# A change to a kernel

A Trainium2 kernel in Tile. Each change is traced through the code before it is run; then its result is given, and at the end why.

## The kernel

This version passes the check below.

~~~python
import math
from contextlib import ExitStack
import concourse.bass as bass
import concourse.tile as tile
from concourse import mybir
from concourse._compat import with_exitstack
from concourse.masks import make_identity
F32 = mybir.dt.float32
I32 = mybir.dt.int32
U32 = mybir.dt.uint32
AF = mybir.ActivationFunctionType
ALU = mybir.AluOpType
AX = mybir.AxisListType
PSUM = bass.MemoryType.PSUM
ENGINES = (
    mybir.EngineType.PE, mybir.EngineType.Activation, mybir.EngineType.DVE,
    mybir.EngineType.Pool, mybir.EngineType.SP,
)
P = 128
LN_EPS = 1e-5
GUESS = 0.375**0.2
GUESS_BITS = 0x5F3759DF + round(math.log2(GUESS) * 2**23)
HEAD_DIM = 16
@with_exitstack
def kernel_body(
    ctx: ExitStack,
    tc: tile.TileContext,
    x: bass.AP,
    wqk: bass.AP,
    wv: bass.AP,
    wu: bass.AP,
    wo: bass.AP,
    cols: bass.AP,
    bv: bass.AP,
    bo: bass.AP,
    gate: bass.AP,
    w0: bass.AP,
    w1: bass.AP,
    w2: bass.AP,
    out: bass.AP,
):
    nc = tc.nc
    B, N, E = x.shape
    NE, _, M = w0.shape
    NT = N // P
    EC = E // P
    MC = M // P
    HPC = P // HEAD_DIM
    T = B * N
    TOPK = 2
    FULL = T * TOPK // P
    USUAL = FULL - NE // 2
    EARLY = 2 * N * TOPK // P - NE + 1
    SURE = T * TOPK // P - NE + 1
    REG = T + P
    ROW = E + 4
    OW = MC * E
    const = ctx.enter_context(tc.tile_pool(name="const", bufs=1))
    xpool = ctx.enter_context(tc.tile_pool(name="x", bufs=B))
    carry = ctx.enter_context(tc.tile_pool(name="carry", bufs=2))
    work = ctx.enter_context(tc.tile_pool(name="work", bufs=2))
    small = ctx.enter_context(tc.tile_pool(name="small", bufs=2))
    blk = ctx.enter_context(tc.tile_pool(name="blk", bufs=4))
    dram = ctx.enter_context(tc.tile_pool(name="dram", bufs=1, space=bass.MemoryType.DRAM))
    psum = ctx.enter_context(tc.tile_pool(name="psum", bufs=8, space=PSUM))
    SLOT = NT * E
    AT = {"kT": 0, "tok": 3, "feat": 9, "uT": 12, "kv": 15}
    COUNT = {"kT": 3, "tok": 6, "feat": 3, "uT": 3, "kv": 3}
    arena = const.tile([P, 16, SLOT], F32, name="arena")
    turns = dict.fromkeys(AT, 0)
    def att(tag):
        i = turns[tag] % COUNT[tag]
        turns[tag] += 1
        if tag == "kv":
            return arena[:, AT[tag], bass.ts(i, E)]
        return arena[:, AT[tag] + i, :]
    xg = dram.tile([NE * REG + P, ROW], F32, name="xg")
    y = dram.tile([T + P, E], F32, name="y")
    def load(name, src):
        t = const.tile(list(src.shape), F32, tag=name, name=name)
        nc.sync.dma_start(out=t, in_=src)
        return t
    def load_x(b):
        t = xpool.tile([P, NT, E], F32, tag="x", name=f"x_{b}")
        nc.sync.dma_start(out=t, in_=x[b].rearrange("(t p) e -> p t e", p=P))
        return t
    xs = [load_x(0)]
    wqk_sb = load("wqk", wqk.rearrange("(c p) h -> p c h", p=P))
    cols_sb = load("cols", cols)
    wv_sb = load("wv", wv.rearrange("(c p) h -> p c h", p=P))
    xs.append(load_x(1))
    bv_sb = load("bv", bv.partition_broadcast(P))
    wu_sb = load("wu", wu.rearrange("(c p) h -> p c h", p=P))
    xs.append(load_x(2))
    bo_sb = load("bo", bo.partition_broadcast(P))
    wo_sb = load("wo", wo.rearrange("(c p) h -> p c h", p=P))
    gate_sb = load("gate", gate.rearrange("(c p) e -> p c e", p=P))
    for b in range(3, B):
        xs.append(load_x(b))
    hw_sb = [const.tile([P, NE * OW], F32, name=f"w{i}_sb") for i in range(2)]
    for e in range(NE):
        for i, src in enumerate((w0, w1)):
            nc.sync.dma_start(
                out=hw_sb[i][:, bass.ts(e, OW)].rearrange("p (c m) -> p c m", c=EC),
                in_=src[e].rearrange("(c p) m -> p c m", p=P),
            )
    w2_sb = arena[:, 0:NE, :].rearrange("p e w -> p (e w)")
    staging = [arena[:, 12 + i, :] for i in range(4)]
    def load_w2():
        for e in range(NE):
            nc.sync.dma_start(
                out=arena[:, e, :].rearrange("p (c d) -> p c d", c=MC),
                in_=w2[e].rearrange("(c p) d -> p c d", p=P),
            )
    ident = const.tile([P, P], F32)
    make_identity(nc, ident)
    head_mask = const.tile([P, HPC, HEAD_DIM], F32)
    nc.gpsimd.memset(head_mask, 1.0)
    nc.gpsimd.affine_select(
        out=head_mask, in_=head_mask, compare_op=ALU.is_ge, fill=0.0, base=0,
        pattern=[[-HEAD_DIM, HPC], [0, HEAD_DIM]], channel_multiplier=1,
    )
    nc.gpsimd.affine_select(
        out=head_mask, in_=head_mask, compare_op=ALU.is_ge, fill=0.0, base=HEAD_DIM - 1,
        pattern=[[HEAD_DIM, HPC], [0, HEAD_DIM]], channel_multiplier=-1,
    )
    head_mask = head_mask.rearrange("p h d -> p (h d)")
    upto = const.tile([P, NE, NE], F32)
    nc.gpsimd.memset(upto, 1.0)
    nc.gpsimd.affine_select(
        out=upto, in_=upto, compare_op=ALU.is_ge, fill=0.0, base=0,
        pattern=[[1, NE], [-1, NE]], channel_multiplier=0,
    )
    earlier = const.tile([P, P], F32)
    nc.gpsimd.memset(earlier, 1.0)
    nc.gpsimd.affine_select(
        out=earlier, in_=earlier, compare_op=ALU.is_ge, fill=0.0, base=-1,
        pattern=[[1, P]], channel_multiplier=-1,
    )
    ones = const.tile([P, P], F32)
    nc.gpsimd.memset(ones, 1.0)
    def counting(name, shape, pattern, base=0, per_partition=0, dtype=F32):
        t = const.tile(shape, dtype, name=name)
        nc.gpsimd.iota(
            t, pattern=pattern, base=base, channel_multiplier=per_partition,
            allow_small_or_imprecise_dtypes=True,
        )
        return t
    token_i = counting("token", [P, B * NT], [[P, B * NT]], per_partition=1, dtype=I32)
    spare_i = counting("spare", [P, 1], [[0, 1]], base=T, per_partition=1, dtype=I32)
    experts = counting("experts", [P, NE], [[1, NE]])
    spread = counting("spread", [P, NE], [[REG // P, NE]])
    region = counting("region", [P, NE], [[REG, NE]])
    ends = counting("ends", [1, NE, T // P], [[0, NE], [P, T // P]], base=P)
    ordinal = counting("ordinal", [1, FULL, NE], [[1, FULL], [0, NE]])
    rows = counting("rows", [1, FULL], [[P, FULL]])
    step = const.tile([1, NE], F32, name="step")
    nc.gpsimd.memset(step, float(NE * REG))
    done = const.tile([1, NE], F32, name="done")
    empty = const.tile([P, ROW], F32, name="empty")
    nc.gpsimd.memset(empty, 0.0)
    nc.gpsimd.tensor_copy(empty[:, E + 1 : E + 2].bitcast(I32), spare_i)
    def apart(ins, b):
        for group in ("writes", "reads"):
            tc.declare_no_dep(ins.ins, group=group, reason="other rows of xg")
        tc.add_to_no_dep_group("writes", ins.ins)
        for known in range(b):
            tc.add_to_no_dep_group(f"after {known}", ins.ins)
    apart(nc.sync.dma_start(out=xg[NE * REG : NE * REG + P, :], in_=empty), 0)
    def layernorm(dst, src, b, which):
        mv = small.tile([P, NT, 2], F32, tag="mv", name=f"mv_{which}_{b}")
        for t in range(NT):
            st = small.tile([P, 6], F32, tag="st", name=f"st_{which}_{b}_{t}")
            nc.vector.bn_stats(out=st, in_=src[:, t, :])
            nc.vector.bn_aggr(out=mv[:, t, :], in_=st)
        var = small.tile([P, NT], F32, tag="var", name=f"var_{which}_{b}")
        nc.vector.tensor_scalar(var, mv[:, :, 1], LN_EPS, None, ALU.add)
        rs = small.tile([P, NT], F32, tag="rs", name=f"rs_{which}_{b}")
        nt = small.tile([P, NT], F32, tag="nt", name=f"nt_{which}_{b}")
        nc.vector.tensor_scalar(nt.bitcast(I32), var.bitcast(I32), 1, None, ALU.arith_shift_right)
        nc.vector.tensor_scalar(
            rs.bitcast(I32), nt.bitcast(I32), -1.0, float(GUESS_BITS), ALU.mult, ALU.add
        )
        nc.vector.tensor_tensor(nt, rs, rs, ALU.mult)
        nc.vector.tensor_tensor(nt, nt, var, ALU.mult)
        nc.vector.scalar_tensor_tensor(nt, nt, -1.25 / GUESS**3, nt, ALU.add, ALU.mult)
        nc.vector.scalar_tensor_tensor(rs, nt, 1.875 / GUESS, rs, ALU.add, ALU.mult)
        nc.vector.tensor_tensor(nt, rs, rs, ALU.mult)
        nc.vector.scalar_tensor_tensor(nt, nt, -0.5, var, ALU.mult, ALU.mult)
        nc.vector.scalar_tensor_tensor(rs, nt, 1.5, rs, ALU.add, ALU.mult)
        nc.vector.scalar_tensor_tensor(nt, mv[:, :, 0], -1.0, rs, ALU.mult, ALU.mult)
        for t in range(NT):
            if t % 2:
                nc.scalar.activation(
                    dst[:, t, :], src[:, t, :], AF.Identity, bias=nt[:, t : t + 1], scale=rs[:, t : t + 1]
                )
            else:
                nc.vector.tensor_scalar(
                    dst[:, t, :], src[:, t, :], rs[:, t : t + 1], nt[:, t : t + 1], ALU.mult, ALU.add
                )
    def transposed(src, c, name):
        ps = psum.tile([P, N], F32, tag="a", name=name)
        for t in range(NT):
            nc.tensor.transpose(ps[:, bass.ts(t, P)], src[:, t, bass.ts(c, P)], ident)
        return ps
    def attention(b):
        xb = xs[b]
        xn = att("tok").rearrange("p (t e) -> p t e", t=NT)
        layernorm(xn, xb, b, "1")
        for t in range(NT):
            nc.gpsimd.tensor_tensor(xb[:, t, :], xb[:, t, :], bo_sb, ALU.add)
        yield
        xT = att("feat").rearrange("p (c n) -> p c n", c=EC)
        for c in range(EC):
            nc.scalar.copy(xT[:, c, :], transposed(xn, c, f"xTp_{b}_{c}"))
        yield
        kT = att("kT").rearrange("p (c n) -> p c n", c=EC)
        for c in range(EC):
            ps = psum.tile([P, N], F32, tag="a", name=f"qp_{b}_{c}")
            for k in range(EC):
                nc.tensor.matmul(
                    ps, lhsT=wqk_sb[:, k, bass.ts(c, P)], rhs=xT[:, k, :],
                    start=(k == 0), stop=(k == EC - 1),
                )
            ex = work.tile([P, N], F32, tag="ex", name=f"ex_{b}_{c}", bufs=4)
            nc.scalar.activation(ex, ps, AF.Exp, bias=cols_sb[:, 0, c : c + 1])
            nc.vector.tensor_scalar(ex, ex, 1.0, -1.0, ALU.min, ALU.add)
            nc.vector.scalar_tensor_tensor(
                kT[:, c, :], ps, cols_sb[:, 0, c : c + 1], ex, ALU.add, ALU.max
            )
        yield
        v = att("tok").rearrange("p (t e) -> p t e", t=NT)
        for t0 in range(0, NT, 2):
            ps = psum.tile([P, 2, E], F32, tag="a", name=f"vp_{b}_{t0}")
            for t in range(t0, t0 + 2):
                for k in range(EC):
                    nc.tensor.matmul(
                        ps[:, t - t0, :], lhsT=xT[:, k, bass.ts(t, P)], rhs=wv_sb[:, k, :],
                        start=(k == 0), stop=(k == EC - 1),
                    )
            vz = work.tile([P, 2, E], F32, tag="ex", name=f"vz_{b}_{t0}", bufs=4)
            nc.vector.tensor_tensor(
                vz, ps, bv_sb.unsqueeze(1).to_broadcast([P, 2, E]), ALU.add
            )
            nc.scalar.activation(v[:, t0 : t0 + 2, :], vz, AF.Silu)
        uT = att("uT").rearrange("p (c n) -> p c n", c=EC)
        for c in range(EC):
            ps = psum.tile([P, N], F32, tag="a", name=f"up_{b}_{c}")
            for k in range(EC):
                nc.tensor.matmul(
                    ps, lhsT=wu_sb[:, k, bass.ts(c, P)], rhs=xT[:, k, :],
                    start=(k == 0), stop=(k == EC - 1),
                )
            nc.scalar.activation(uT[:, c, :], ps, AF.Silu, bias=cols_sb[:, 1, c : c + 1])
        yield
        kn = att("tok").rearrange("p (t e) -> p t e", t=NT)
        for t0 in range(0, NT, 2):
            ps = psum.tile([P, 2, E], F32, tag="a", name=f"knp_{b}_{t0}")
            for t in range(t0, t0 + 2):
                for c in range(EC):
                    nc.tensor.transpose(
                        ps[:, t - t0, bass.ts(c, P)], kT[:, c, bass.ts(t, P)], ident
                    )
            nc.vector.tensor_copy(kn[:, t0 : t0 + 2, :], ps)
        yield
        kv = att("kv").rearrange("p (c n) -> p c n", c=EC)
        ps = psum.tile([P, EC, P], F32, tag="a", name=f"kvp_{b}")
        for c in range(EC):
            for t in range(NT):
                nc.tensor.matmul(
                    ps[:, c, :], lhsT=kn[:, t, bass.ts(c, P)], rhs=v[:, t, bass.ts(c, P)],
                    start=(t == 0), stop=(t == NT - 1),
                )
        nc.vector.tensor_tensor(
            kv, ps, head_mask.unsqueeze(1).to_broadcast([P, EC, P]), ALU.mult
        )
        yield
        o = att("tok").rearrange("p (t e) -> p t e", t=NT)
        for t0 in range(0, NT, 2):
            ps = psum.tile([P, 2, E], F32, tag="a", name=f"op_{b}_{t0}")
            for t in range(t0, t0 + 2):
                for c in range(EC):
                    nc.tensor.matmul(
                        ps[:, t - t0, bass.ts(c, P)], lhsT=kT[:, c, bass.ts(t, P)],
                        rhs=kv[:, c, :], start=True, stop=True,
                    )
            nc.scalar.copy(o[:, t0 : t0 + 2, :], ps)
        yield
        layernorm(o, o, b, "2")
        yield
        yT = att("feat").rearrange("p (c n) -> p c n", c=EC)
        for c in range(EC):
            nc.scalar.activation(
                yT[:, c, :], transposed(o, c, f"oTp_{b}_{c}"), AF.Identity,
                bias=cols_sb[:, 3, c : c + 1], scale=cols_sb[:, 2, c : c + 1],
            )
            nc.vector.tensor_tensor(yT[:, c, :], yT[:, c, :], uT[:, c, :], ALU.mult)
        yield
        x1 = xb
        for t0 in range(0, NT, 2):
            ps = psum.tile([P, 2, E], F32, tag="a", name=f"ap_{b}_{t0}")
            for t in range(t0, t0 + 2):
                for c in range(EC):
                    nc.tensor.matmul(
                        ps[:, t - t0, :], lhsT=yT[:, c, bass.ts(t, P)], rhs=wo_sb[:, c, :],
                        start=(c == 0), stop=(c == EC - 1),
                    )
            nc.vector.tensor_tensor(
                x1[:, t0 : t0 + 2, :], ps, xb[:, t0 : t0 + 2, :], ALU.add
            )
        ins = nc.scalar.dma_start(
            out=y[b * N : (b + 1) * N, :].rearrange("(t p) e -> p t e", p=P), in_=x1
        )
        tc.declare_no_dep(ins.ins, group="adds", reason="other rows of y")
        for known in range(b):
            tc.add_to_no_dep_group(f"after {known}", ins.ins)
        yield
        hn = carry.tile([P, NT, TOPK, ROW], F32, tag="hn", name=f"hn_{b}")
        for k in range(TOPK):
            nc.gpsimd.tensor_copy(
                hn[:, :, k, E + 1 : E + 2].bitcast(I32), token_i[:, b * NT : (b + 1) * NT].unsqueeze(2)
            )
            nc.gpsimd.memset(hn[:, :, k, E + 2 : ROW], 0.0)
        layernorm(hn[:, :, 0, 0:E], x1, b, "3")
        for t in range(NT):
            nc.gpsimd.tensor_copy(hn[:, t, 1, 0:E], hn[:, t, 0, 0:E])
        yield
        hT = att("feat").rearrange("p (c n) -> p c n", c=EC)
        for c in range(EC):
            nc.scalar.copy(hT[:, c, :], transposed(hn[:, :, 0, 0:E], c, f"hTp_{b}_{c}"))
        yield
        mask = small.tile([P, NT + 1, NE], F32, tag="mask", name=f"mask_{b}")
        nc.gpsimd.tensor_copy(mask[:, 0, :], state["count"])
        ps = psum.tile([P, NT, NE], F32, tag="a", name=f"lp_{b}")
        for t in range(NT):
            for k in range(EC):
                nc.tensor.matmul(
                    ps[:, t, :], lhsT=hT[:, k, bass.ts(t, P)], rhs=gate_sb[:, k, :],
                    start=(k == 0), stop=(k == EC - 1),
                )
        yield
        best = small.tile([P, NT, 8], F32, tag="best", name=f"best_{b}")
        chosen = small.tile([P, NT, 8], U32, tag="chosen", name=f"chosen_{b}")
        for t in range(NT):
            ins = nc.vector.max(best[:, t, :], ps[:, t, :])
            if b == 2:
                tc.keep_in_program_order(ins)
            nc.vector.max_index(chosen[:, t, :], best[:, t, :], ps[:, t, :])
        four = [P, NT, TOPK, NE]
        sel = small.tile(four, F32, tag="sel", name=f"sel_{b}")
        nc.vector.tensor_tensor(
            sel, chosen[:, :, 0:TOPK].unsqueeze(3).to_broadcast(four),
            experts.unsqueeze(1).unsqueeze(1).to_broadcast(four), ALU.is_equal,
        )
        nc.vector.tensor_tensor(mask[:, 1:, :], sel[:, :, 0, :], sel[:, :, 1, :], ALU.add)
        yield
        pos = psum.tile([P, NT, NE], F32, tag="a", name=f"pos_{b}")
        nc.tensor.matmul(pos, lhsT=earlier, rhs=mask[:, 1:, :], start=True, stop=False)
        for d in range(NT):
            nc.tensor.matmul(
                pos[:, d:, :], lhsT=ones, rhs=mask[:, 0 : NT - d, :], start=False, stop=(d == NT - 1)
            )
        at = small.tile(four, F32, tag="at", name=f"at_{b}")
        nc.vector.tensor_tensor(at, sel, pos.unsqueeze(2).to_broadcast(four), ALU.mult)
        idx_i = small.tile([P, NT, TOPK], I32, tag="idx_i", name=f"idx_i_{b}")
        with nc.allow_low_precision("integers below 2^24"):
            nc.vector.tensor_reduce(idx_i, at, AX.X, ALU.add)
        count = small.tile([P, NE], F32, tag="count", name=f"count_{b}")
        nc.vector.tensor_reduce(count, mask.rearrange("p t e -> p e t"), AX.X, ALU.add)
        state["count"] = count
        two = small.tile([P, NT], F32, tag="two", name=f"two_{b}")
        nc.vector.tensor_tensor(two, best[:, :, 1], best[:, :, 0], ALU.subtract)
        nc.scalar.activation(two, two, AF.Exp)
        sum_ = small.tile([P, NT], F32, tag="sum", name=f"sum_{b}")
        nc.vector.tensor_scalar(sum_, two, 1.0, None, ALU.add)
        nc.vector.reciprocal(hn[:, :, 0, E], sum_)
        nc.vector.tensor_tensor(hn[:, :, 1, E], hn[:, :, 0, E], two, ALU.mult)
        for t in range(NT):
            for k in range(TOPK):
                apart(nc.gpsimd.indirect_dma_start(
                    out=xg[:, :], out_offset=bass.IndirectOffsetOnAxis(ap=idx_i[:, t, k : k + 1], axis=0),
                    in_=hn[:, t, k, :], in_offset=None,
                    bounds_check=NE * REG - 1, oob_is_err=True,
                ), b)
    def total():
        tot = psum.tile([P, NE], F32, tag="a", name="tot")
        nc.tensor.matmul(tot, lhsT=ones, rhs=state["count"], start=True, stop=True)
        return tot
    def last_rows(tot):
        end = const.tile([1, NE], I32, name="end")
        nc.vector.tensor_copy(end, tot[0:1, :])
        first = const.tile([1, NE], I32, name="first")
        nc.vector.tensor_scalar(
            first, end, P.bit_length() - 1, P.bit_length() - 1,
            ALU.arith_shift_right, ALU.logical_shift_left,
        )
        return [(f"last_{e}", B - 1, e, first[:, e : e + 1], None) for e in range(NE)], end
    def pad(end):
        loads, starts = nc.values_load_multi_w_load_instructions(
            end, engines=[mybir.EngineType.SP], min_val=0, max_val=NE * REG,
            skip_runtime_bounds_check_because="a region's start and a count",
        )
        for ins in loads:
            tc.keep_in_program_order(ins)
        for row in starts:
            apart(nc.sync.dma_start(out=xg[bass.ds(row, P), :], in_=empty), B - 1)
    def plan(tot, n, b, name):
        vec = [1, NE]
        def tmp(shape, what):
            return small.tile(shape, F32, tag=what, name=f"{what}_{name}", bufs=1)
        c = tmp(vec, "c")
        nc.vector.tensor_tensor(c, tot[0:1, :], region[0:1], ALU.subtract)
        full = [1, NE, T // P]
        over = tmp(full, "over")
        nc.vector.tensor_tensor(
            over, c.unsqueeze(2).to_broadcast(full), ends, ALU.is_ge
        )
        new = tmp(vec, "new")
        nc.vector.tensor_reduce(new, over, AX.X, ALU.add)
        if b == B - 1:
            nc.vector.tensor_tensor(new, new, done, ALU.subtract)
        sq = tmp([1, NE, NE], "sq")
        nc.vector.tensor_tensor(
            sq, new.unsqueeze(1).to_broadcast([1, NE, NE]), upto[0:1], ALU.mult
        )
        cum = tmp(vec, "cum")
        nc.vector.tensor_reduce(cum, sq, AX.X, ALU.add)
        cumex = tmp(vec, "cumex")
        nc.vector.tensor_tensor(cumex, cum, new, ALU.subtract)
        base = tmp(vec, "base")
        if b == B - 1:
            nc.vector.tensor_tensor(base, done, cumex, ALU.subtract)
            nc.vector.scalar_tensor_tensor(base, base, float(P), region[0:1], ALU.mult, ALU.add)
        else:
            nc.vector.scalar_tensor_tensor(base, cumex, -float(P), region[0:1], ALU.mult, ALU.add)
        nc.vector.tensor_tensor(
            step[:, 0 : NE - 1], base[:, 1:NE], base[:, 0 : NE - 1], ALU.subtract
        )
        grid = [1, n, NE]
        behind = tmp(grid, "behind")
        nc.vector.tensor_tensor(
            behind, ordinal[:, 0:n, :], cum.unsqueeze(1).to_broadcast(grid), ALU.is_ge
        )
        which = tmp([1, n], "which")
        nc.vector.tensor_reduce(which, behind, AX.X, ALU.add)
        nc.vector.tensor_tensor(
            behind, behind, step.unsqueeze(1).to_broadcast(grid), ALU.mult
        )
        first = tmp([1, n], "first")
        nc.vector.tensor_reduce(first, behind, AX.X, ALU.add)
        nc.vector.scalar_tensor_tensor(
            first, first, base[:, 0:1], rows[:, 0:n], ALU.add, ALU.add
        )
        table = const.tile([1, 2, n], I32, name=f"table_{name}")
        ins = nc.vector.tensor_scalar(table[:, 0, :], first, float(NE * REG), None, ALU.min)
        tc.keep_in_program_order(ins)
        ins = nc.vector.tensor_scalar(table[:, 1, :], which, float(NE - 1), float(OW), ALU.min, ALU.mult)
        tc.keep_in_program_order(ins)
        if b == B - 1:
            state["found"] = const.tile([1, 1], I32, name="found")
            nc.vector.tensor_copy(state["found"], cum[:, NE - 1 : NE])
        else:
            nc.vector.tensor_scalar(done, cumex, -1.0, float(n), ALU.mult, ALU.add)
            nc.vector.scalar_tensor_tensor(done, done, 0.0, new, ALU.max, ALU.min)
        return [
            (f"{name}_{j}", b, None, table[0:1, 0, j : j + 1], table[0:1, 1, j : j + 1])
            for j in range(n)
        ]
    def read(entry, most, *engines):
        loads, (value,) = nc.values_load_multi_w_load_instructions(
            entry, engines=list(engines), min_val=0, max_val=most,
            skip_runtime_bounds_check_because="plan() keeps it within them",
        )
        for ins in loads:
            tc.keep_in_program_order(ins)
        return value
    def fetch(block):
        j, b, e, row, place = block
        row = read(row, NE * REG, mybir.EngineType.SP)
        g = blk.tile([P, ROW], F32, tag="g", name=f"g_{j}", bufs=8)
        ins = nc.sync.dma_start(out=g, in_=xg[bass.ds(row, P), :])
        tc.declare_no_dep(ins.ins, group=f"after {b}", reason="rows of batches up to b")
        tc.add_to_no_dep_group("reads", ins.ins)
        return block, g
    def turn(block, g):
        j, b, e, row, place = block
        ps = psum.tile([P, EC, P], F32, tag="a", name=f"gp_{j}")
        for c in range(EC):
            nc.tensor.transpose(ps[:, c, :], g[:, bass.ts(c, P)], ident)
        gT = arena[:, 8, bass.ts(state["turned"] % 4, E)].rearrange("p (c n) -> p c n", c=EC)
        state["turned"] += 1
        nc.scalar.copy(gT, ps)
        if e is not None:
            return block, [sb[:, bass.ts(e, OW)] for sb in hw_sb], g, gT
        at = read(place, (NE - 1) * OW, mybir.EngineType.Activation, mybir.EngineType.DVE)
        w = []
        for i, copy in enumerate((nc.scalar.copy, nc.vector.tensor_copy)):
            w.append(staging[state["staged"] % 4])
            state["staged"] += 1
            copy(w[i], hw_sb[i][:, bass.ds(at, OW)])
        return block, w, g, gT
    def half(i, block, w, g, gT):
        ps = psum.tile([P, MC, P], F32, tag="a", name=f"hp_{block[0]}_{i}")
        for m in range(MC):
            for k in range(EC):
                nc.tensor.matmul(
                    ps[:, m, :], lhsT=w[i][:, bass.ds(k * M + m * P, P)],
                    rhs=gT[:, k, :], start=(k == 0), stop=(k == EC - 1),
                )
        return ps
    def hidden(s, block, w, g, gT):
        ps = half(1, block, w, g, gT)
        it = work.tile([P, MC, P], F32, tag="ex", name=f"it_{block[0]}", bufs=4)
        nc.vector.tensor_tensor(it, s, ps, ALU.mult)
        return block, g, it
    def finish(block, g, it):
        j, b, e, row, place = block
        if e is not None:
            at = e * OW
        else:
            at = read(place, (NE - 1) * OW, mybir.EngineType.PE)
        ps = psum.tile([P, E], F32, tag="a", name=f"eo_{j}")
        for m in range(MC):
            nc.tensor.matmul(
                ps, lhsT=it[:, m, :], rhs=w2_sb[:, bass.ds(at + m * E, E)],
                start=(m == 0), stop=(m == MC - 1),
            )
        ys = blk.tile([P, E], F32, tag="ys", name=f"ys_{j}")
        nc.vector.tensor_scalar(ys, ps, g[:, E : E + 1], None, ALU.mult)
        full = block in held
        if full and block is held[0]:
            nc.gpsimd.dma_start(out=whole, in_=y[0:T, :])
        ins = nc.gpsimd.indirect_dma_start(
            out=whole[:, :] if full else y[:, :], out_offset=bass.IndirectOffsetOnAxis(ap=g[:, E + 1 : E + 2].bitcast(I32), axis=0),
            in_=ys, in_offset=None, bounds_check=(T if full else T + P) - 1, oob_is_err=True, compute_op=ALU.add,
        )
        if full:
            return
        tc.declare_no_dep(ins.ins, group=f"after {b}", reason="tokens of batches up to b")
        tc.add_to_no_dep_group("adds", ins.ins)
    whole = out.rearrange("b n e -> (b n) e")
    fetched, turned, made, held = [], [], [], []
    def advance(block=None):
        if block is not None:
            fetched.append(fetch(block))
        if fetched and (len(fetched) > 1 or block is None):
            turned.append(turn(*fetched.pop(0)))
        block = turned.pop(0) if turned and (len(turned) > 1 or not fetched) else None
        if block:
            s = work.tile([P, MC, P], F32, tag="s", name=f"s_{block[0][0]}")
            nc.scalar.activation(s, half(0, *block), AF.Silu)
        if made:
            finish(*made.pop(0))
        if block:
            made.append(hidden(s, *block))
    state = {"staged": 0, "turned": 0, "count": spread}
    STAGES = 15
    W2_AT = 9
    begin = [0, 4, 8, 12]
    running = [attention(b) for b in range(B)]
    ready = []
    for at in range(max(begin) + STAGES + 1):
        for b in range(B):
            if begin[b] <= at < begin[b] + STAGES:
                next(running[b], None)
        if at == begin[B - 1] + W2_AT:
            load_w2()
        if at == begin[1] + STAGES - 1:
            ready += [None] * 1 + plan(total(), EARLY, 1, "early")
        if at == begin[B - 1] + STAGES:
            tot = total()
            last, end = last_rows(tot)
        if ready:
            block = ready.pop(0)
            if block:
                advance(block)
    for block in ready:
        advance(block)
    pad(end)
    blocks = plan(tot, FULL - EARLY, B - 1, "full")
    held += blocks[: SURE - EARLY]
    rare = blocks[USUAL - EARLY :]
    for block in last + blocks[SURE - EARLY : USUAL - EARLY] + held:
        advance(block)
    while fetched or turned or made:
        advance()
    many = read(state["found"], FULL, *ENGINES)
    with tc.If(many > USUAL - EARLY):
        zero = xpool.tile([P, NT, E], F32, tag="x", name="zero")
        nc.gpsimd.memset(zero, 0.0)
        for b in range(B):
            nc.sync.dma_start(out=y[b * N : (b + 1) * N, :].rearrange("(t p) e -> p t e", p=P), in_=zero)
        for block in rare:
            advance(block)
        while fetched or turned or made:
            advance()
        for b in range(B):
            extra = xpool.tile([P, NT, E], F32, tag="x", name=f"extra_{b}")
            nc.sync.dma_start(out=extra, in_=y[b * N : (b + 1) * N, :].rearrange("(t p) e -> p t e", p=P))
            nc.gpsimd.dma_start(
                out=out[b].rearrange("(t p) e -> p t e", p=P), in_=extra, accum_op=ALU.add
            )
_OUT = ((4, 512, 256), "float32")
def kernel(**inputs):
    import numpy as _np
    import concourse.bacc as _bacc
    import concourse.tile as _tile
    from concourse import mybir as _mybir
    from concourse.bass_utils import run_bass_kernel_spmd as _run
    def given(name):
        return _np.ascontiguousarray(inputs[name])
    laid = {
        "x": given("L0_attn_x"),
        "wqk": given("L0_attn_Wqk"),
        "wv": given("L0_attn_Wv"),
        "wu": given("L0_attn_Wu"),
        "wo": given("L0_attn_Wo"),
        "cols": _np.ascontiguousarray(
            _np.stack(
                [given(n).reshape(-1, 128) for n in ("L0_attn_bqk", "L0_attn_bu", "L0_attn_ln_g", "L0_attn_ln_b")]
            ).transpose(2, 0, 1)
        ),
        "bv": given("L0_attn_bv"),
        "bo": given("L0_attn_bo"),
        "gate": given("L0_ffn_gate_kernel"),
        "w0": given("L0_ffn_w0_kernel"),
        "w1": given("L0_ffn_w1_kernel"),
        "w2": given("L0_ffn_wo_kernel"),
    }
    nc = _bacc.Bacc("TRN2", target_bir_lowering=False, num_devices=1)
    args = [
        nc.dram_tensor(f"in_{n}_dram", a.shape, _mybir.dt.from_np(a.dtype), kind="ExternalInput").ap()
        for n, a in laid.items()
    ]
    args.append(nc.dram_tensor("out_0_dram", _OUT[0], _mybir.dt.from_np(_np.dtype(_OUT[1])), kind="ExternalOutput").ap())
    with _tile.TileContext(nc) as tc:
        kernel_body(tc, *args)
    r = _run(nc, [{f"in_{n}_dram": a for n, a in laid.items()}], core_ids=[0])
    return r.results[0]["out_0_dram"]
~~~

## The check

Each version is built for the chip and then run in the instruction-level simulator with its race detector on. The run must end, and the outputs must be finite and agree with the reference within bounds. A version can fail by a data race, a semaphore race, a deadlock, NaN or inf, wrong values, a read of memory that it has not written, or a refusal by the build. The simulator fills memory that was never written with NaN and refuses most reads of bytes that still belong to an earlier tile. Tile gives a tile its slot at its first write; tiles of one tag take their slots in the order in which the code first writes them, while other ready work may be reordered; a deadlock over slots is found when the kernel is built. The race detector takes semaphore waits and drains, with what follows from them, as order. Queue order serves between TensorE's matmuls and transposes, except in the row-tile case below; on another engine it does not order a compute instruction's write after an earlier compute instruction's read, whatever the distance. It also counts as data races, when nothing orders them, two engines on one PSUM bank and 32-partition quadrant, reads included; two matmuls from different row tiles of one tiling mode into one bank and quadrant; and two Pool instructions in which different Q7 cores both read or both write the same 16 partitions, the cores being counted from each operand's start partition. A wait on an engine's compute instruction covers its earlier compute instructions. Most reads of SBUF or PSUM bytes last written under another tensor's name are refused, padding included.

## Change 1, to the kernel above

~~~diff
--- before.py
+++ after.py
@@ -21,6 +21,7 @@
 GUESS = 0.375**0.2
 GUESS_BITS = 0x5F3759DF + round(math.log2(GUESS) * 2**23)
 HEAD_DIM = 16
+HALF = 64
 @with_exitstack
 def kernel_body(
     ctx: ExitStack,
@@ -264,15 +265,21 @@
             nc.vector.tensor_copy(kn[:, t0 : t0 + 2, :], ps)
         yield
         kv = att("kv").rearrange("p (c n) -> p c n", c=EC)
-        ps = psum.tile([P, EC, P], F32, tag="a", name=f"kvp_{b}")
+        ps = psum.tile([P, EC, HALF], F32, tag="a", name=f"kvp_{b}")
         for c in range(EC):
             for t in range(NT):
-                nc.tensor.matmul(
-                    ps[:, c, :], lhsT=kn[:, t, bass.ts(c, P)], rhs=v[:, t, bass.ts(c, P)],
-                    start=(t == 0), stop=(t == NT - 1),
-                )
+                for j in range(0, P, HALF):
+                    here = bass.ds(c * P + j, HALF)
+                    nc.tensor.matmul(
+                        ps[j : j + HALF, c, :], lhsT=kn[:, t, here], rhs=v[:, t, here],
+                        start=(t == 0), stop=(t == NT - 1), tile_position=(0, j),
+                    )
+        four = [P, EC, P // HALF, HALF]
         nc.vector.tensor_tensor(
-            kv, ps, head_mask.unsqueeze(1).to_broadcast([P, EC, P]), ALU.mult
+            kv.rearrange("p c (j d) -> p c j d", d=HALF),
+            ps.unsqueeze(2).to_broadcast(four),
+            head_mask.rearrange("p (j d) -> p j d", d=HALF).unsqueeze(1).to_broadcast(four),
+            ALU.mult,
         )
         yield
         o = att("tok").rearrange("p (t e) -> p t e", t=NT)
@@ -342,9 +349,7 @@
         best = small.tile([P, NT, 8], F32, tag="best", name=f"best_{b}")
         chosen = small.tile([P, NT, 8], U32, tag="chosen", name=f"chosen_{b}")
         for t in range(NT):
-            ins = nc.vector.max(best[:, t, :], ps[:, t, :])
-            if b == 2:
-                tc.keep_in_program_order(ins)
+            nc.vector.max(best[:, t, :], ps[:, t, :])
             nc.vector.max_index(chosen[:, t, :], best[:, t, :], ps[:, t, :])
         four = [P, NT, TOPK, NE]
         sel = small.tile(four, F32, tag="sel", name=f"sel_{b}")
@@ -452,10 +457,8 @@
             first, first, base[:, 0:1], rows[:, 0:n], ALU.add, ALU.add
         )
         table = const.tile([1, 2, n], I32, name=f"table_{name}")
-        ins = nc.vector.tensor_scalar(table[:, 0, :], first, float(NE * REG), None, ALU.min)
-        tc.keep_in_program_order(ins)
-        ins = nc.vector.tensor_scalar(table[:, 1, :], which, float(NE - 1), float(OW), ALU.min, ALU.mult)
-        tc.keep_in_program_order(ins)
+        nc.vector.tensor_scalar(table[:, 0, :], first, float(NE * REG), None, ALU.min)
+        nc.vector.tensor_scalar(table[:, 1, :], which, float(NE - 1), float(OW), ALU.min, ALU.mult)
         if b == B - 1:
             state["found"] = const.tile([1, 1], I32, name="found")
             nc.vector.tensor_copy(state["found"], cum[:, NE - 1 : NE])
@@ -565,7 +568,7 @@
                 next(running[b], None)
         if at == begin[B - 1] + W2_AT:
             load_w2()
-        if at == begin[1] + STAGES - 1:
+        if at == begin[1] + STAGES:
             ready += [None] * 1 + plan(total(), EARLY, 1, "early")
         if at == begin[B - 1] + STAGES:
             tot = total()
~~~

### Trace

1. The diff, hunk by hunk.
 - `HALF = 64`: a new module constant.
 - kv block: `kvp_{b}` shrinks to `[P, EC, HALF]` (PSUM tag "a"). Each matmul splits into two column tiles with `tile_position=(0, j)`, and the masked multiply becomes four-dimensional, writing the arena `kv` slot.
 - `max` for `b == 2`: loses `keep_in_program_order`.
 - `plan`: both writes of `table` lose `keep_in_program_order`.
 - Main loop: the early `plan` moves from `at == begin[1] + STAGES - 1` (18) to 19. It touches `ready`, `state["count"]`, the tag "a" tile `tot`, and the timing of staging, `gT` and w2 in the arena.

2. Sizes. `_OUT` gives B=4, N=512, E=256, so NT=4, EC=2 and SLOT=1024. `arena[:, e, :].rearrange("p (c d) -> p c d", c=MC)` with d=E gives MC=4, M=512 and OW=1024. `w2_sb` covers slots 0..NE-1 while `gT` sits in slot 8, which fits NE=8; EARLY is then 16-8+1=9. Each kvp partition holds 2*64*4 = 512 bytes, inside one 2 KiB bank.

3. Matmul legality. `lhsT=kn[:, t, here]` is 128 partitions by 64 columns, `rhs` is 128 by 64, and the output is `ps[j : j + HALF, c, :]`, 64 partitions by 64. Does the position agree with the operands? The operands start at SBUF partition 0, giving row 0; the output starts at 0 or 64, giving column 0 or 64. The Trainium skill (TensorE page) requires exactly this match, at 0/32/64/96. A 128-row by 64-column tile uses all rows. The skill states no fp32 ban on column tiling; how the builder treats fp32 here is not printed. `here` runs over [0,64), [64,128), [128,192), [192,256), all within E.

4. Accumulation bits. Order for c=0: t=0 j=0 start, t=0 j=64 start, t=1 j=0, t=1 j=64, ..., t=3 j=64 stop. Two groups are open at once in one bank. Does the second start wipe the first? The j=0 group covers quadrants 0 and 1, the j=64 group quadrants 2 and 3. The skill (PSUM page) says `first_mm` clears the bank times the quadrants written, and that groups in different quadrants of a bank are independent. Then c=1 t=0 clears the bits of quadrants 0 and 1, but c=0 stopped at t=3 and its data stays; only bits are cleared. Each start overwrites its own 64 columns and t=1..3 add. The sums are whole.

5. PSUM race. Both tiles write one bank, in different quadrants and from the same row tile 0. The check's matmul rule names different row tiles; between these, queue order serves. The DVE read of `ps` follows all 16 matmuls through Tile's dependency on the tile. No unordered pair appears.

6. Values. `ps[p, c, d]` for p in [64J, 64J+64) is the sum over tokens of kn column c*128+p times v column c*128+64J+d. The multiply writes kv[p, c, jj, d] = ps[p,c,d] * mask[p, jj*64+d]. The mask is one only if (64jj+d)//16 == p//16. For p=70: columns 64..79, so jj=1 and d=0..15, and J=1 agrees. For p=20: columns 16..31, jj=0, J=0. For p=127: columns 112..127, jj=1, d=48..63. Where jj differs from J the mask is zero and finite products vanish. The kept entries equal the old ones.

7. Operand shapes. `ps.unsqueeze(2).to_broadcast(four)` gives free dims 2, 2 (step 0), 64. The mask view gives 2 (step 0), 2, 64. The output view of 256 arena elements gives 2, 2, 64. All are a partition plus three free dims, the rank already used by `sel` and `at`. One input is PSUM and the other SBUF, legal for VectorE. All 128 partitions and all 128 elements of `ps` were written: no NaN. kv has 256 elements, all written. Does the name `four` leak into routing? `four = [P, NT, TOPK, NE]` is assigned again before `sel` uses it, and `four` is local to each generator.

8. Removed order on `table`. Could a register load read `table` before it is written? The writer is DVE, and readers run on SP, Activation, DVE and PE, so an ordering hint on the writer could not itself replace a semaphore wait. `end` and `state["found"]` are written with no such hint and read through the same call, so the data dependency carries those loads. `table` gets the same dependency.

9. Removed order on `max` for batch 2. It reads `lp_2` and writes `best_2`; the data edges remain to `max_index` and to the subtraction. Could freedom here deadlock slots? `best` and `chosen` have two buffers and are first written in code order. `best_0` dies in step 14, `best_1` in step 18, before `best_2` at 21 in code. `lp_2` is held until its DVE reads, which wait on nothing later. The remaining kept instructions (register loads) still follow code order, so no backward edge arises. Loads may now run earlier; the register allocator's limit is not printed, and no count of live registers can be formed from these lines.

10. Moved plan: does `total()` see the right count? `attention` has 14 yields, so its last segment is index 14. Batch 1 (begin 4) ends at 18, setting `count_1`. At 19, batch 2 is at index 11 and batch 3 at 7; neither sets the count. Batch 2 sets it at 22. So `total()` at 19 still covers two batches, as `EARLY` and group "after 1" assume. `count_1` lives in one of two slots; `count_3`, written at 26, reuses it after readers `tot` (19) and `mask_2` (20).

11. `ready` after the shift. At 19 the None pops; 20..27 pop blocks 0..7; block 8 remains. The earlier placement emptied at 27. Is block 8 lost? `for block in ready: advance(block)` follows the loop and takes it before `pad(end)` and the full plan. The full plan starts from `done`, which counts all nine, so no block repeats or drops. `last_rows(tot)` at 27 precedes it but only computes `first` and `end`.

12. Arena overlap after the shift. Block 0 is fetched at 20 and turned at 21, writing `gT` in slot 8 and staging slots 12 and 13. Batch 3's uT is slot 12 (turn 3 of 3), last read at index 8, at=20, before 21. Batch 3's `o` is last read at 20; kv slot 15 is last read at 18. `load_w2` is at 21, and the first `finish` falls at 23, after it. Moving later only widens these gaps.

13. Dependency groups. Early fetches declare no dependency on "after 1" members, among them the scatters of batches 2 and 3. Block 8, now later in code, still reads rows filled by batches 0 and 1, whose scatters keep their edges. Its add to `y` touches tokens of batches 0 and 1, written at 9 and 13. Adds remain ordered among themselves, since they are members of "adds" but do not declare it. `pad` comes after block 8 and writes rows from each region's end, beyond its full blocks.

14. Weighing. The riskiest new access is the pair of interleaved accumulation groups in one bank; `ps[j : j + HALF, c, :]` with j in {0, 64} puts them in separate quadrants and closes it. Residual doubt is the builder's handling of fp32 `tile_position` and scheduling without the hints. No fault was found; the forecast is a pass.

Verdict before the run: it passes the check (chance of passing: 79 in 100).

### Result

The version passed the check.

## Why change 1 passed

A near version read memory that it had not written, or went out of bounds:

~~~text
RuntimeError: Attempt to read data for psum tensor kvp_0_295 (id: 11) accessed memory that's potentially conflicting with
  - qp_0_0_210 (line 219, id: 3)
~~~

From that version to this one:

~~~diff
--- before.py
+++ after.py
@@ -22,4 +22,5 @@
 GUESS_BITS = 0x5F3759DF + round(math.log2(GUESS) * 2**23)
 HEAD_DIM = 16
+HALF = 64
 @with_exitstack
 def kernel_body(
@@ -265,16 +266,19 @@
         yield
         kv = att("kv").rearrange("p (c n) -> p c n", c=EC)
-        ps = psum.tile([P, EC, P], F32, tag="a", name=f"kvp_{b}")
+        ps = psum.tile([P, EC, HALF], F32, tag="a", name=f"kvp_{b}")
         for c in range(EC):
             for t in range(NT):
-                for j in range(P // 32):
-                    here = bass.ds(c * P + j * 32, 32)
+                for j in range(0, P, HALF):
+                    here = bass.ds(c * P + j, HALF)
                     nc.tensor.matmul(
-                        ps[j * 32 : (j + 1) * 32, c, j * 32 : (j + 1) * 32],
-                        lhsT=kn[:, t, here], rhs=v[:, t, here],
-                        start=(t == 0), stop=(t == NT - 1), tile_position=(0, j * 32),
+                        ps[j : j + HALF, c, :], lhsT=kn[:, t, here], rhs=v[:, t, here],
+                        start=(t == 0), stop=(t == NT - 1), tile_position=(0, j),
                     )
+        four = [P, EC, P // HALF, HALF]
         nc.vector.tensor_tensor(
-            kv, ps, head_mask.unsqueeze(1).to_broadcast([P, EC, P]), ALU.mult
+            kv.rearrange("p c (j d) -> p c j d", d=HALF),
+            ps.unsqueeze(2).to_broadcast(four),
+            head_mask.rearrange("p (j d) -> p j d", d=HALF).unsqueeze(1).to_broadcast(four),
+            ALU.mult,
         )
         yield
~~~

The place most easily broken is the coverage of `kvp_{b}`. The masked multiply reads the whole tile, so every element it reads must first be written through this tile, here by the matmuls. Here `ps[j : j + HALF, c, :]` with j in {0, 64} writes 64 partitions by all 64 columns for each c. That covers 128 partitions and 2*64 = 128 elements per partition, exactly what `ps.unsqueeze(2).to_broadcast(four)` reads. The repeated wrong-head entries are finite, and `head_mask` zeroes them.

The near version kept a `[P, EC, P]` tile but wrote only `ps[j * 32 : (j + 1) * 32, c, j * 32 : (j + 1) * 32]`: 32 of 128 columns in each quadrant. Its multiply read all of `ps`. The message names a read of `kvp_0_295` meeting bytes of `qp_0_0_210`, an earlier tag "a" tile, so a later zero mask could not excuse the read. The deciding rule, that most reads of bytes still belonging to an earlier tile are refused, comes from the check and this message.

The interleaved groups also hold: the Trainium skill's PSUM page makes accumulation groups in different quadrants of one bank independent, and j = 0 and j = 64 use quadrants 0-1 and 2-3.

The trace in hindsight. Step 7 decided it, with "All 128 partitions and all 128 elements of `ps` were written"; step 4 closed the accumulation bits and step 6 the masked values. Step 14 ranked the accumulation groups as riskiest, while the near run failed on coverage.

The pass settles, for this build and simulator, the fp32 `tile_position` doubt of steps 3 and 14 and the removed order hints of steps 8 and 9. Step 9's "no backward edge arises" leaned on unprinted scheduler and register-allocator behaviour. Step 2's NE=8 was inferred from the arena slots, since the weight shapes are not printed. Behaviour on a chip: not run.

To carry over. When a matmul into a PSUM tile is cut into column tiles, compare the union of the written blocks with everything the evacuation reads; a mask applied afterwards does not make unwritten elements readable under this check.
